# A change to a kernel

A Trainium2 kernel in raw Bass. Each change is traced through the code before it is run; then its result is given, and at the end why.

## The inputs

From the reference program:

~~~python
kernel_name = 'mk_audio_tower_d1_tok_audfeat4096_r4_b67b80'
~~~

The reference program's inputs, by name, type and shape:

~~~text
x: float32 [32, 256, 256]
L0_tok_W_proj: float32 [1024, 1024]
L0_tok_b_proj: float32 [1024]
L0_tok_ln_g: float32 [1024]
L0_tok_ln_b: float32 [1024]
L0_tok_W_wgen: float32 [1024, 40]
L0_tok_b_wgen: float32 [40]
L0_tok_W_ff: float32 [1024, 1024]
L0_tok_b_ff: float32 [1024]
L0_attn_w_qkv: float32 [1536, 1024]
L0_attn_b_qkv: float32 [1536]
L0_attn_w_o: float32 [1024, 512]
L0_attn_b_o: float32 [1024]
L0_ffn_up: float32 [16, 64, 256]
L0_ffn_down: float32 [16, 256, 64]
L0_ffn_perm: int32 [1024]
~~~

## The kernel

This version passes the check below. Parts that the changes do not touch are left out, as marked.

~~~python
import concourse.bass as bass
from concourse import mybir
from contextlib import ExitStack
BATCH, FRAMES, CHANNELS, STRIDE = 32, 256, 256, 4
SEQ = FRAMES // STRIDE
D = CHANNELS * STRIDE
TOKENS = BATCH * SEQ
P = 128
KB = D // P
N = 512
CH = TOKENS // N
TILES = N // P
TAPS, CONV_HEADS = 5, 8
LOGITS = TAPS * CONV_HEADS
PART = 512
HEAD = 64
PAIRS = PART // P
FF_HEADS, FF_IN, FF_MID = 16, 64, 256
FFB = 2 * FF_MID // P
# ... lines 20 to 25 left out
UNITS = TILES * CONV_HEADS
def audio_tower(nc, x_t, w_proj, w_ff, w_gen, w_qkv_t, w_o_t, up, down, vecs, b_gen, perm, *outs):
# ... lines 28 to 31 left out
    vals_s = nc.dram_tensor("vals_s", [CH, P, PAIRS * N], F32, kind="Internal").ap()
    h2_s = [nc.dram_tensor(f"h2_s{c}", [D, N], F32, kind="Internal").ap() for c in range(CH)]
    stat_s = nc.dram_tensor("stat_s", [2 * CH, 2, N], F32, kind="Internal").ap()
    band_s = nc.dram_tensor("band_s", [UNITS * BAND], F32, kind="Internal").ap()
    ctx = ExitStack()
    with ctx:
        base = (nc.sbuf_base + 63) // 64 * 64
        def place(name, shape, dt, at):
            return nc.alloc_sbuf_tensor_at(name, shape, dt, offset=base + at)
        def sem(name):
            return ctx.enter_context(nc.semaphore(name))
        KIB = 1024
        R1, R2, CONST = 0, 64 * KIB, 128 * KIB
        STAGE = CONST + 7 * KIB
        LNT = STAGE + 8 * KIB
        E = LNT + 10 * KIB
        ident = place("ident", [P, P], F32, CONST)
# ... lines 49 to 56 left out
        maskf = place("maskf", [P, P], F32, LNT)
# ... lines 58 to 66 left out
        wg_raw = place("wg_raw", [P, KB, LOGITS], F32, LNT + 6 * KIB)
        acc = place("acc", [P, N], F32, LNT)
        sq = place("sq", [P, 2, N], F32, LNT + 2 * KIB)
        vacc = place("vacc", [P, N], F32, LNT + 6 * KIB)
        rstd = place("rstd", [P, N], F32, LNT + 8 * KIB)
# ... lines 72 to 103 left out
        wk_h = place("wk_h", [P, KB, PART], F32R, R1 + 32 * KIB)
        wk_l = place("wk_l", [P, KB, PART], F32R, R1 + 48 * KIB)
        wv_h = place("wv_h", [P, KB, PART], F32R, R2)
        wv_l = place("wv_l", [P, KB, PART], F32R, R2 + 16 * KIB)
        wq_h = place("wq_h", [P, KB, PART], F32R, R2 + 32 * KIB)
        wq_l = place("wq_l", [P, KB, PART], F32R, R2 + 48 * KIB)
        xc_h = place("xc_h", [P, KB, N], F32R, E)
        xc_l = place("xc_l", [P, KB, N], F32R, E + 16 * KIB)
        qk_h = place("qk_h", [P, 2, N], F32R, E + 32 * KIB)
        qk_l = place("qk_l", [P, 2, N], F32R, E + 36 * KIB)
        pr = place("pr", [P, 2, N], F32, E + 40 * KIB)
        pt_h = place("pt_h", [P, 2, N], F32R, E + 44 * KIB)
        pt_l = place("pt_l", [P, 2, N], F32R, E + 48 * KIB)
        vo = place("vo", [P, N], F32, E + 52 * KIB)
        wo_h = place("wo_h", [P, PAIRS, D], F32R, R2)
        wo_l = place("wo_l", [P, PAIRS, D], F32R, R2 + 16 * KIB)
# ... lines 120 to 125 stand in the diff
        dn_h = place("dn_h", [P, KB * FFB, P], F32R, R1 + 32 * KIB)
        dn_l = place("dn_l", [P, KB * FFB, P], F32R, R1 + 48 * KIB)
        gt = place("gt", [P, FFB, N], F32, R2)
        g_h = place("g_h", [P, FFB, N], F32R, R2 + 8 * KIB)
        g_l = place("g_l", [P, FFB, N], F32R, R1)
        hg = place("hg", [P, 2 * KB, N], F32, R2 + 16 * KIB)
        dd = place("dd", [P, KB, N], F32, R2 + 48 * KIB)
        xd_h = place("xd_h", [P, KB, N], F32R, E)
        xd_l = place("xd_l", [P, KB, N], F32R, E + 16 * KIB)
        mtd = place("mtd", [P, N], F32, E + 48 * KIB)
        rtd = place("rtd", [P, N], F32, E + 50 * KIB)
        bank = [ctx.enter_context(nc.psum_tensor(f"bank{i}", [P, N], F32)) for i in range(8)]
        LN_BANK = 6
        const_ld = sem("const_ld")
        masks_ok = sem("masks_ok")
# ... lines 141 to 162 left out
        c_ld, xc_sc, xc_hi, xc_lo, xc_used = (sem(s) for s in ("c_ld", "xc_sc", "xc_hi", "xc_lo", "xc_used"))
        v_mm, v_hi, v_lo, qk_mm, qk_hi, qk_lo = (
            sem(s) for s in ("v_mm", "v_hi", "v_lo", "qk_mm", "qk_hi", "qk_lo"))
        s_mm, s_masked, s_max, s_sub, s_exp, s_sum, s_rec, s_norm = (
            sem(s) for s in ("s_mm", "s_masked", "s_max", "s_sub", "s_exp", "s_sum", "s_rec", "s_norm"))
        pt_mm, pt_hi, pt_lo, pv_mm, vo_ev, vo_st = (
            sem(s) for s in ("pt_mm", "pt_hi", "pt_lo", "pv_mm", "vo_ev", "vo_st"))
        vs_ld, vs_hi, vs_lo, vs_used, o_mm, o_ev = (
            sem(s) for s in ("vs_ld", "vs_hi", "vs_lo", "vs_used", "o_mm", "o_ev"))
# ... lines 172 to 177 left out
        def since(e, s, c, per, k):
            if isinstance(c, int):
                if c * per + k > 0:
                    e.wait_ge(s, c * per + k)
            else:
                e.wait_ge(s, c * per + k)
# ... lines 184 to 188 left out
        def released(e, c, k, blocks, used, done):
            if k < blocks - 1:
                since(e, used, c, blocks - 1, k + 1)
            else:
                since(e, done, c, 8, 8)
        def weight_units():
            units = []
            for half in range(2):
                for k in range(KB):
                    cols = slice(half * N, half * N + N)
                    units.append((w_proj[k * P:(k + 1) * P, cols], wp_h[:, k, cols], wp_l[:, k, cols], "v"))
            for half in range(2):
                for k in range(KB):
                    cols = slice(half * N, half * N + N)
                    units.append((w_ff[k * P:(k + 1) * P, cols], wf_h[:, k, cols], wf_l[:, k, cols], "g"))
# ... lines 204 to 209 left out
            for half in range(2):
                for k in range(PAIRS):
                    cols = slice(half * N, half * N + N)
                    units.append((w_o_t[k * P:(k + 1) * P, cols], wo_h[:, k, cols], wo_l[:, k, cols], "g"))
            for k in range(0, KB, 2):
                src = up[2 * k:2 * k + 4].rearrange("(a s) d m -> (s d) a m", s=2)
                units.append((src, up_h[:, k:k + 2, :], up_l[:, k:k + 2, :], "g"))
            for head in range(0, FF_HEADS, 4):
                src = down[head:head + 4].rearrange("h (b p) d -> p h b d", p=P)
                sl = slice(2 * head, 2 * head + 8)
                units.append((src, dn_h[:, sl, :], dn_l[:, sl, :], "g"))
            return units
        units = weight_units()
        U_PROJ, U_FF, U_V, U_QK, U_O, U_UP, U_DN, U_END = 0, 16, 32, 40, 56, 64, 68, 72
# ... lines 224 to 229 left out
        def unit_load(e, u):
            if u >= 4:
                who = 0 if units[u - 4][3] == "v" else 1
                e.wait_ge((w_lo_v, w_lo_g)[who], lo_before[who][u - 3])
            src = units[u][0]
            if u >= U_DN:
                for i in range(4):
                    e.dma_start(stage[:, u % 4, i * P:(i + 1) * P].rearrange("p (b d) -> p b d", b=2),
                                src[:, i]).then_inc(stage_ld[u % 4], 16)
            else:
                dst = stage[:, u % 4, :]
                if u >= U_UP:
                    for i in range(2):
                        for s in range(2):
                            e.dma_start(stage[64 * s:64 * s + 64, u % 4, i * FF_MID:(i + 1) * FF_MID],
                                        up[4 * (u - U_UP) + 2 * i + s]).then_inc(stage_ld[u % 4], 16)
                else:
                    e.dma_start(dst, src).then_inc(stage_ld[u % 4], 16)
# ... lines 248 to 262 left out
        def unit_hi(act, u):
            act.wait_ge(stage_ld[u % 4], slot_count(u))
            for i, (st, h, _) in enumerate(unit_views(u)):
                ins = act.activation(h, st, ACT.Copy)
            ins.then_inc(w_hi, 1)
        def unit_lo(e, u):
# ... lines 269 to 271 left out
            for i, (st, h, l) in enumerate(unit_views(u)):
                ins = e.tensor_tensor(l, st, h.bitcast(F32), ALU.subtract)
# ... lines 274 to 288 left out
        def ln_center_dve(v, L, k, src, dst):
            if k == 0:
                since(v, ln_mean, L, 1, 1)
            v.tensor_tensor(dst, src, bank[LN_BANK][:, :], ALU.subtract).then_inc(ln_d, 1)
# ... lines 293 to 321 left out
        def stat_copy_act(act, L, S):
# ... lines 323 to 325 left out
            act.activation(mean_t[:, :], bank[LN_BANK][:, :], ACT.Copy).then_inc(st_copied, 1)
        def stat_center_dve(v, L, S, k, src):
# ... lines 328 to 331 left out
            v.tensor_tensor(sq[:, k % 2, :], src, mean_t[:, :], ALU.subtract).then_inc(ln_d, 1)
# ... lines 333 to 338 left out
        def stat_var_pe(pe, L, S, b=LN_BANK):
# ... lines 340 to 350 left out
        def _(sp):
            for k in range(KB):
                unit_load(sp, U_PROJ + k)
# ... lines 354 to 358 left out
            for k in range(KB):
                unit_load(sp, U_PROJ + KB + k)
            sp.wait_ge(zero_ok, 1)
            sp.dma_start(band_s.rearrange("(p n) -> p n", p=P), zero[:, :]).then_inc(band_zeroed, 16)
            for u in range(U_FF, U_FF + 4):
                unit_load(sp, u)
# ... lines 365 to 401 left out
            def band_load(n):
# ... lines 403 to 407 left out
                src = band_s.rearrange("(u n) -> u n", u=UNITS)[:, TAPS - 1:TAPS - 1 + P * P]
                dst = band0 if n == 0 else band
                sp.dma_start(dst[:, :, :], src.rearrange("u (t n) -> t u n", t=P)).then_inc(band_ld, 16)
# ... lines 411 to 425 left out
            for u in range(U_FF + 4, U_V):
                unit_load(sp, u)
# ... lines 428 to 443 left out
            for c in range(CH):
# ... lines 445 to 447 left out
                    b_load(c + 2)
                if c == CH - 1:
                    for u in range(U_V, U_V + 4):
                        unit_load(sp, u)
                for m in range(KB):
                    if m == 2 and c + 1 < CH:
                        band_skew(c + 1)
                        band_load(c + 1)
                    ff_store(c, m)
                    if m == 5 and c == CH - 2:
                        sp.wait_ge(band_ld, 16 * CH)
                        c_load(0)
                    if m + 2 < KB:
                        res_load(c, m + 2)
            for u in range(U_V + 4, U_O):
# ... lines 463 to 473 stand in the diff
                elif c == 1:
                    sp.wait_ge(pv_mm, 8 * CH)
                else:
                    sp.wait_ge(ln_d, 8 * (2 * CH + c - 1))
                for g in range(2):
                    if c >= 2:
                        sp.wait_ge(o_st[c % 2][g], 16 * (c // 2))
                    sp.dma_start(h2[c % 2][:, 4 * g:4 * g + 4, :], h1_s[c, :, g * 4 * N:(g + 1) * 4 * N])\
                      .then_inc(o_ld[c % 2][g], 16)
            def vo_store(c, m):
                sp.wait_ge(vo_ev, 8 * c + 2 * m + 2)
                sp.dma_start(vals_s[c, :, m * N:(m + 1) * N], vo[:, :]).then_inc(vo_st, 16)
            c_load(1)
            for c in range(CH):
# ... lines 488 to 501 stand in the diff
            h2_load(1)
            def d_stat_load(n):
                sp.wait_ge(st_st, 32 * (CH + n + 1))
                if n > 0:
                    sp.wait_ge(xd_sc, 8 * n)
                sp.dma_start(mtd[:, :], stat_s[CH + n, 0].partition_broadcast(P)).then_inc(d_ld, 16)
                sp.dma_start(rtd[:, :], stat_s[CH + n, 1].partition_broadcast(P)).then_inc(d_ld, 16)
            for c in range(CH):
                if c + 1 < CH:
                    vs_load(c + 1)
                if c > 0:
                    stat_store(CH + c - 1, 0)
                for g in range(2):
                    sp.wait_ge(o_ev, 8 * c + 4 * g + 4)
                    sp.dma_start(h2_s[c][g * 4 * P:(g + 1) * 4 * P, :].rearrange("(k p) n -> p k n", p=P),
# ... lines 517 to 530 left out
        def _(g):
            for t, value in ((ident, 0.0), (mean_w, 1.0 / D), (eps, EPS), (valid, 1.0), (maskf, 1.0), (negs, OTHER)):
                g.memset(t[:, :], value).then_inc(masks_ok, 1)
            g.wait_ge(masks_ok, 6)
            g.affine_select(out=ident[:, :], in_=ident[:, :], compare_op=ALU.not_equal, fill=1.0, base=0,
# ... lines 536 to 549 left out
            def a_sum(c, ks):
                for k in ks:
# ... lines 552 to 582 left out
            for u in range(U_V, U_O):
                if units[u][3] == "g":
                    unit_lo(g, u)
            with g.Fori(1, CH) as n:
# ... lines 587 to 589 left out
                for k in range(KB):
                    g.tensor_tensor(dc[:, k, :], dc[:, k, :], rstd[:, :], ALU.mult).then_inc(xc_sc, 1)
            g.wait_ge(v_mm, 4 * CH)
            for u in range(U_O, U_UP):
# ... lines 594 to 604 left out
            def gather(n):
                for half in range(2):
                    g.wait_ge(o_st[n % 2][half], 16 * (n // 2 + 1))
                if n == 1:
                    g.wait_ge(o_mm, 8 * CH)
# ... lines 610 to 636 left out
        def _(act):
            act.dma_start(wg_raw[:, :, :], w_gen.rearrange("(k p) n -> p k n", p=P)).then_inc(wg_ok, 16)
            def a_high(c, k):
                since(act, a_ld[k], c, 16, 16)
                released(act, c - 1, k, KB, a_used, a_mm)
                act.activation(xa_h[:, k, :], xs[:, k, :], ACT.Copy).then_inc(a_hi, 1)
            for k in range(KB):
                unit_hi(act, U_PROJ + k)
                a_high(0, k)
            for k in range(KB):
                unit_hi(act, U_PROJ + KB + k)
            act.wait_ge(wg_ok, 16)
            act.activation(wg_h[:, :, :], wg_raw[:, :, :], ACT.Copy).then_inc(wg_ok, 1)
# ... lines 650 to 674 left out
            def y_base(n, k):
# ... lines 676 to 678 left out
                src, dst = (db0, yb0) if isinstance(n, int) and n == 0 else (db, yb)
                act.activation(dst[:, k, :], src[:, k, :], ACT.Identity,
                               bias=vec[:, LN_B + k:LN_B + k + 1]).then_inc(y_b, 1)
            def y_high(n, k):
                since(act, yr_used, n, 8, k - 1)
                src = db0 if isinstance(n, int) and n == 0 else db
                act.activation(yr_h[:, k % 2, :], src[:, k, :], ACT.Identity,
                               bias=vec[:, LN_B + k:LN_B + k + 1]).then_inc(yr_hi, 1)
            def gate_logits(n):
                since(act, yr_used, n, 8, 8)
                since(act, lgt_mm, n - 1, 1, 1)
                act.activation(lg[:, :], bank[7][0:LOGITS, :], ACT.Copy).then_inc(lg_ev, 1)
# ... lines 691 to 693 left out
            def turn_evac(n, h):
                since(act, yt_mm, n, 8, h + 1)
                since(act, cv_mm, n, 8, h - 1)
                act.activation(yt_h[:, h % 2, :], bank[YT_BANK + h % 2][:, :], ACT.Copy).then_inc(yt_hi, 1)
                since(act, at_mm, n, 8, h + 1)
                act.activation(ar_h[:, h % 2, :], bank[AT_BANK + h % 2][:, :], ACT.Copy).then_inc(ar_hi, 1)
            def conv_high(n, h):
                since(act, cv_mm, n, 8, h + 1)
                act.activation(cv_h[:, h, :], bank[CV_BANK + h % 2][:, :], ACT.Copy).then_inc(cv_hi, 1)
# ... lines 703 to 725 left out
            for u in range(U_FF, U_FF + 4):
                unit_hi(act, u)
# ... lines 728 to 737 left out
            for u in range(U_FF + 4, U_FF + 8):
                unit_hi(act, u)
# ... lines 740 to 743 left out
            def c_std(n):
                if isinstance(n, int) and n == 0:
                    last = lambda e: e.wait_ge(st_st, 32 * CH)
                else:
                    last = lambda e: since(e, xc_sc, n - 1, 8, 8)
                ln_std_act(act, n + CH, last)
            def xc_high(n, k):
                since(act, xc_sc, n, 8, k + 1)
                released(act, n - 1, k, KB, xc_used, qk_mm)
                act.activation(xc_h[:, k, :], dc[:, k, :], ACT.Copy).then_inc(xc_hi, 1)
            def b_step(c, ahead):
                first = isinstance(c, int) and c == 0
                for k in range(KB if ahead else 0):
                    y_base(c + 1, k)
                    y_high(c + 1, k)
                    if first:
                        unit_hi(act, U_FF + 8 + k)
# ... lines 761 to 780 left out
                    if h == CONV_HEADS:
                        ff_relu(c, 6)
                    if ahead and h > 0:
                        conv_high(c + 1, h - 1)
                ff_relu(c, 7)
            chunks(act, 0, CH - 1, lambda c: b_step(c, True))
            b_step(CH - 1, False)
            def c_softmax_exp(c, m):
                for j in range(2):
                    since(act, s_sub, c, 8, 2 * m + j + 1)
                    act.activation(pr[:, j, :], pr[:, j, :], ACT.Exp).then_inc(s_exp, 1)
            def c_qk(c, m):
                for i, b0 in ((0, B_Q), (1, B_K)):
                    since(act, qk_mm, c, 8, 2 * m + i + 1)
                    if i == 0:
# ... lines 796 to 806 stand in the diff
                    since(act, pv_mm, c, 8, 2 * m + j + 1)
                    if j == 0:
                        since(act, vo_st, c, 64, 16 * m)
                    act.activation(vo[rowsj, :], bank[7][rowsj, :], ACT.Identity,
                                   bias=vec[rowsj, B_V + m:B_V + m + 1]).then_inc(vo_ev, 1)
            for u in range(U_V, U_V + 16):
                unit_hi(act, u)
            def c_values(c, ts):
                for t in ts:
# ... lines 816 to 821 stand in the diff
            c_qk(0, 0)
            def c_step(c, ahead):
                later = not (isinstance(c, int) and c == 0)
                c_softmax_exp(c, 0)
                if later:
                    c_vals(c - 1, PAIRS - 1)
                    c_values(c, range(TILES))
                if ahead:
                    c_squares(c + 1)
                c_qk(c, 1)
                c_pt(c, 0)
                c_softmax_exp(c, 1)
# ... lines 834 to 845 stand in the diff
                    for k in range(KB):
                        xc_high(c + 1, k)
# ... lines 848 to 853 stand in the diff
                if ahead:
                    c_qk(c + 1, 0)
# ... lines 856 to 873 stand in the diff
            def xd_high(n, k):
                since(act, xd_sc, n, 8, k + 1)
                since(act, up_mm, n - 1, 32, 4 * k + 4)
                act.activation(xd_h[:, k, :], dd[:, k, :], ACT.Copy).then_inc(xd_hi, 1)
            for c in range(CH):
                if c > 0:
                    L = 2 * CH + c - 1
                    if c == 1:
                        act.wait_ge(vo_st, 64 * CH)
                    stat_copy_act(act, L, CH + c - 1)
                    for k in range(KB):
                        stat_square_act(act, L, k)
                if c + 1 < CH:
                    vs_high(c + 1, range(PAIRS - 1))
                if c > 0:
                    stat_std_act(act, L, VAR_BANK)
                if c + 1 < CH:
                    vs_high(c + 1, [PAIRS - 1])
# ... lines 892 to 895 left out
            def gelus(c, a):
                for i in range(FFB):
# ... lines 898 to 902 left out
                    act.activation(g_h[:, i, :], gt[:, i, :], ACT.Copy).then_inc(g_hi, 1)
# ... lines 904 to 921 left out
        def _(v):
            def a_low(c, k):
                since(v, a_hi, c, 8, k + 1)
                v.tensor_tensor(xa_l[:, k, :], xs[:, k, :], xa_h[:, k, :].bitcast(F32),
                                ALU.subtract).then_inc(a_lo, 1)
# ... lines 927 to 932 left out
            v.tensor_tensor(wg_l[:, :, :], wg_raw[:, :, :], wg_h[:, :, :].bitcast(F32), ALU.subtract).then_inc(wg_ok, 1)
# ... lines 934 to 943 left out
            def y_center(n, k):
# ... lines 945 to 947 left out
                v.tensor_tensor(t[:, k, :], t[:, k, :], mt[:, :], ALU.subtract).then_inc(y_cent, 1)
# ... lines 949 to 953 left out
            def y_prep(n, ks=range(KB)):
                for k in ks:
                    y_center(n, k)
                for k in ks:
                    y_scale(n, k)
            def y_low(n, k):
                since(v, y_b, n, 8, k + 1)
                since(v, yr_hi, n, 8, k + 1)
                src = yb0 if isinstance(n, int) and n == 0 else yb
                v.tensor_tensor(yr_l[:, k % 2, :], src[:, k, :], yr_h[:, k % 2, :].bitcast(F32),
                                ALU.subtract).then_inc(yr_lo, 1)
            def gates(n):
# ... lines 966 to 975 left out
                v.tensor_tensor(lg5[:, :, :], lg5[:, :, :], mx5[:, :].unsqueeze(2).to_broadcast(per),
                                ALU.subtract).then_inc(sm5, 1)
# ... lines 978 to 986 left out
            def turn_low(n, h):
                since(v, yt_hi, n, 8, h + 1)
                v.tensor_tensor(yt_l[:, h % 2, :], bank[YT_BANK + h % 2][:, :],
                                yt_h[:, h % 2, :].bitcast(F32), ALU.subtract).then_inc(yt_lo, 1)
                since(v, ar_hi, n, 8, h + 1)
                v.tensor_tensor(ar_l[:, h % 2, :], bank[AT_BANK + h % 2][:, :],
                                ar_h[:, h % 2, :].bitcast(F32), ALU.subtract).then_inc(ar_lo, 1)
            def conv_low(n, h):
                since(v, cv_hi, n, 8, h + 1)
                v.tensor_tensor(cv_l[:, h, :], bank[CV_BANK + h % 2][:, :],
                                cv_h[:, h, :].bitcast(F32), ALU.subtract).then_inc(cv_lo, 1)
# ... lines 998 to 1034 left out
            def c_scale_first():
                ln_rstd_dve(v, CH)
                v.wait_ge(ln_sq, 8 * CH + 8)
                for k in range(KB):
                    v.tensor_tensor(dc[:, k, :], dc[:, k, :], rstd[:, :], ALU.mult).then_inc(xc_sc, 1)
            def xc_low(n, k):
                since(v, xc_hi, n, 8, k + 1)
                since(v, xc_sc, n, 8, k + 1)
                v.tensor_tensor(xc_l[:, k, :], dc[:, k, :], xc_h[:, k, :].bitcast(F32),
                                ALU.subtract).then_inc(xc_lo, 1)
            def c_qk(c, m):
                for i, b0 in ((0, B_Q), (1, B_K)):
                    since(v, qk_hi, c, 8, 2 * m + i + 1)
                    v.scalar_tensor_tensor(out=qk_l[:, i, :], in0=bank[i][:, :],
                                           scalar=vec[:, b0 + m:b0 + m + 1], in1=qk_h[:, i, :].bitcast(F32),
                                           op0=ALU.add, op1=ALU.subtract).then_inc(qk_lo, 1)
            def c_softmax_in(c, m):
                for j in range(2):
# ... lines 1053 to 1058 left out
                                      negs[:, :].unsqueeze(1).to_broadcast([P, TILES, P])).then_inc(s_masked, 1)
                    since(v, s_masked, c, 8, i)
                    v.tensor_reduce(smax[:, j, :], view, AX.X, ALU.max).then_inc(s_max, 1)
                    since(v, s_max, c, 8, i)
                    since(v, pt_mm, c, 8, i - 2)
                    v.tensor_tensor(pr[:, j, :].rearrange("p (t n) -> p t n", t=TILES), view,
                                    smax[:, j, :].unsqueeze(2).to_broadcast([P, TILES, P]),
                                    ALU.subtract).then_inc(s_sub, 1)
            def c_softmax_out(c, m):
                for j in range(2):
                    i = 2 * m + j + 1
                    view = pr[:, j, :].rearrange("p (t n) -> p t n", t=TILES)
                    since(v, s_exp, c, 8, i)
                    v.tensor_reduce(ssum[:, j, :], view, AX.X, ALU.add).then_inc(s_sum, 1)
                    since(v, s_sum, c, 8, i)
                    v.reciprocal(ssum[:, j, :], ssum[:, j, :]).then_inc(s_rec, 1)
# ... lines 1075 to 1084 stand in the diff
            for k in range(KB):
                xc_low(0, k)
            for u in range(U_V, U_V + 16):
                if units[u][3] == "v":
                    unit_lo(v, u)
            def c_values(c, ts):
                for t in ts:
                    since(v, v_hi, c, 4, t + 1)
                    v.tensor_tensor(v_l[:, t, :], bank[t][:, :], v_h[:, t, :].bitcast(F32),
                                    ALU.subtract).then_inc(v_lo, 1)
            c_values(0, range(TILES))
            for u in range(U_V + 16, U_O):
# ... lines 1097 to 1102 stand in the diff
                c_softmax_out(c, 0)
                if later:
                    c_values(c, range(TILES))
                if ahead:
                    c_center(c + 1)
                c_qk(c, 1)
                c_pt(c, 0)
                c_softmax_in(c, 1)
                c_softmax_out(c, 1)
# ... lines 1112 to 1117 stand in the diff
                c_softmax_out(c, 2)
                if ahead:
                    for k in range(KB):
                        xc_low(c + 1, k)
                c_qk(c, 3)
                c_pt(c, 2)
                c_softmax_in(c, 3)
# ... lines 1125 to 1138 stand in the diff
                    v.wait_ge(o_mm, 8 * c + m + 1)
                    v.scalar_tensor_tensor(out=h2[c % 2][:, m, :], in0=bank[m][:, :],
                                           scalar=vec[:, B_O + m:B_O + m + 1], in1=h2[c % 2][:, m, :],
                                           op0=ALU.add, op1=ALU.add).then_inc(o_ev, 1)
            def o_center(c, ks):
                for k in ks:
                    stat_center_dve(v, 2 * CH + c, CH + c, k, h2[c % 2][:, k, :])
            def d_prep(n, ks):
                for k in ks:
                    if k == 0:
                        since(v, g_ld, n, 16 * KB, 16 * KB)
                        since(v, d_ld, n, 32, 32)
                    since(v, xd_lo, n - 1, 8, k + 1)
                    since(v, xd_hi, n - 1, 8, k + 1)
                    if isinstance(n, int):
                        dst, src, mean = dd[:, k, :], hg[:, hg_block(n) + k, :], mtd[:, :]
                    else:
                        dst, src, mean = dd[:, k:k + 1, :], hg[:, bass.ds(hg_block(n) + k, 1), :], mtd[:, :].unsqueeze(1)
                    v.tensor_tensor(dst, src, mean, ALU.subtract).then_inc(d_cent, 1)
                for k in ks:
                    since(v, d_cent, n, 8, k + 1)
                    v.tensor_tensor(dd[:, k, :], dd[:, k, :], rtd[:, :], ALU.mult).then_inc(xd_sc, 1)
            def xd_low(n, k):
                since(v, xd_sc, n, 8, k + 1)
# ... lines 1163 to 1169 stand in the diff
                o_evac(c, A_GROUPS[0])
                if c > 0:
                    o_center(c - 1, range(4, KB))
                o_evac(c, A_GROUPS[1])
                if c + 1 < CH:
                    o_low(c + 1, range(PAIRS - 1))
                else:
                    d_prep(0, range(4, KB))
                o_evac(c, A_GROUPS[2])
                if c + 1 < CH:
                    o_low(c + 1, [PAIRS - 1])
                if c > 0:
                    stat_recip_dve(v, 2 * CH + c - 1)
                if c == CH - 2:
                    d_prep(0, range(4))
            xd_low(0, 0)
            xd_low(0, 1)
            def d_add(c, a):
                since(v, g_used, c, 32, 4 * a + 4)
                if isinstance(c, int):
                    dst, src = hg[:, hg_block(c) + a, :], bank[4 + a % 2][:, :]
                else:
                    dst, src = hg[:, bass.ds(hg_block(c) + a, 1), :], bank[4 + a % 2][:, :].unsqueeze(1)
                v.tensor_tensor(dst, src, dst, ALU.add).then_inc(d_ev, 1)
            def d_step(c, ahead):
                first = isinstance(c, int) and c == 0
                for a in range(KB):
                    for i in range(FFB):
                        since(v, g_hi, c, 32, 4 * a + i + 1)
                        v.tensor_tensor(g_l[:, i, :], gt[:, i, :], g_h[:, i, :].bitcast(F32),
                                        ALU.subtract).then_inc(g_lo, 1)
# ... lines 1201 to 1218 left out
        def _(pe):
            def a_group(c, g, k):
# ... lines 1221 to 1229 left out
                for m in ms:
                    cols = slice(m * P, (m + 1) * P)
                    mm = split3(pe, bank[m][:, :], (wp_h[:, k, cols], wp_l[:, k, cols]),
                                (xa_h[:, k, :], xa_l[:, k, :]), k == 0, k == KB - 1)
                    if k == KB - 1:
                        mm.then_inc(a_mm, 1)
                if g == 2 and k < KB - 1:
                    mm.then_inc(a_used, 1)
# ... lines 1238 to 1253 left out
            def gate_block(n, k):
# ... lines 1255 to 1260 left out
                mm = split3(pe, bank[7][0:LOGITS, :], (wg_h[:, k, :], wg_l[:, k, :]),
                            (yr_h[:, k % 2, :], yr_l[:, k % 2, :]), k == 0, k == KB - 1)
                mm.then_inc(yr_used, 1)
            def gate_turn(n):
                for t in range(TILES):
                    mm = pe.transpose(bank[gate_turn_bank(n)][:, t * LOGITS:(t + 1) * LOGITS],
                                      lg[:, t * P:(t + 1) * P], ident[0:LOGITS, 0:LOGITS])
                mm.then_inc(lgt_mm, 1)
            def turn(n, h):
# ... lines 1270 to 1279 left out
                for t in range(TILES):
                    mm = pe.transpose(bank[YT_BANK + h % 2][:, t * P:(t + 1) * P], y[:, h, t * P:(t + 1) * P],
                                      ident[:, :])
                mm.then_inc(yt_mm, 1)
# ... lines 1284 to 1287 left out
                for t in range(TILES):
                    mm = pe.transpose(bank[AT_BANK + h % 2][:, t * P:(t + 1) * P], b[:, t * CONV_HEADS + h, :],
                                      ident[:, :])
                mm.then_inc(at_mm, 1)
            def conv(n, h):
# ... lines 1293 to 1298 left out
                for t in range(TILES):
                    cols = slice(t * P, (t + 1) * P)
                    mm = split3(pe, bank[CV_BANK + h % 2][:, cols], (yt_h[:, h % 2, cols], yt_l[:, h % 2, cols]),
                                (ar_h[:, h % 2, cols], ar_l[:, h % 2, cols]), True, True)
                mm.then_inc(cv_mm, 1)
            def ff_group(c, g, k):
# ... lines 1305 to 1309 left out
                for m in ms:
                    cols = slice(m * P, (m + 1) * P)
                    mm = split3(pe, bank[m][:, :], (wf_h[:, k, cols], wf_l[:, k, cols]),
                                (cv_h[:, k, :], cv_l[:, k, :]), k == 0, k == KB - 1)
                    if k == KB - 1:
                        mm.then_inc(ff_mm, 1)
# ... lines 1316 to 1375 left out
            def c_values(c, ts):
                if isinstance(c, int) and c == 0:
                    pe.wait_ge(ff_ev, 8 * CH)
                elif 2 in ts:
                    since(pe, pt_lo, c - 1, 8, 8)
                else:
                    since(pe, qk_lo, c, 8, 2)
                for k in range(KB):
# ... lines 1384 to 1386 left out
                    for t in ts:
                        cols = slice(t * P, (t + 1) * P)
                        mm = split3(pe, bank[t][:, :], (xc_h[:, k, cols], xc_l[:, k, cols]),
                                    (wv_h[:, k, :], wv_l[:, k, :]), k == 0, k == KB - 1)
                        if k == KB - 1:
                            mm.then_inc(v_mm, 1)
            def c_qk(c, m, beside=None):
# ... lines 1394 to 1398 left out
                cols = slice(m * P, (m + 1) * P)
                for k in range(KB):
# ... lines 1401 to 1404 left out
                    for i, (wh, wl) in enumerate(((wq_h, wq_l), (wk_h, wk_l))):
                        mm = split3(pe, bank[i][:, :], (wh[:, k, cols], wl[:, k, cols]),
                                    (xc_h[:, k, :], xc_l[:, k, :]), k == 0, k == KB - 1)
                        if k == KB - 1:
                            mm.then_inc(qk_mm, 1)
                    if m == PAIRS - 1 and k < KB - 1:
                        mm.then_inc(xc_used, 1)
                    if beside and k == 3:
                        beside()
            def c_scores(c, m):
                since(pe, qk_lo, c, 8, 2 * m + 2)
                for j in range(2):
                    since(pe, s_sub, c, 8, 2 * m + j - 1)
                    r = slice(HEAD * j, HEAD * j + HEAD)
                    for t in range(TILES):
                        cols = slice(t * P, (t + 1) * P)
# ... lines 1421 to 1427 stand in the diff
                        since(pe, v_lo, c, 4, 4)
# ... lines 1429 to 1435 stand in the diff
                    since(pe, pt_lo, c, 8, 2 * m + j + 1)
                    since(pe, vo_ev, c, 8, 2 * m + j)
                    since(pe, v_lo, c, 4, 4)
                    for t in range(TILES):
                        cols = slice(t * P, (t + 1) * P)
                        pair = slice(m * P, (m + 1) * P)
                        mm = split3(pe, bank[7][:, cols], (v_h[:, t, pair], v_l[:, t, pair]),
                                    (pt_h[:, j, cols], pt_l[:, j, cols]), True, True)
                    mm.then_inc(pv_mm, 1)
            def c_step(c, ahead):
                later = not (isinstance(c, int) and c == 0)
                c_scores(c, 0)
                if later:
                    c_values(c, (0, 1))
                    c_mix(c - 1, 3)
                    c_values(c, (2, 3))
                if ahead:
                    ln_mean_pe(pe, c + 1 + CH)
                c_qk(c, 1)
                c_turn(c, 0)
                c_scores(c, 1)
                c_qk(c, 2, (lambda: ln_var_pe(pe, c + 1 + CH)) if ahead else None)
                c_mix(c, 0)
                c_turn(c, 1)
                c_scores(c, 2)
                c_qk(c, 3)
                c_mix(c, 1)
                c_turn(c, 2)
# ... lines 1464 to 1476 stand in the diff
                    wait_units(pe, U_O + PAIRS * g + k + 1)
                if k == 0 and c > 0:
                    pe.wait_ge(o_ev, 8 * (c - 1) + ms[-1] + 1)
                if k == 0 and g == 1 and c > 1:
                    pe.wait_ge(ln_std, 2 * CH + c - 1)
                if k == 0 and g == 2 and c > 0:
                    pe.wait_ge(st_copied, CH + c)
                if g == 0:
                    since(pe, vs_lo, c, 4, k + 1)
                for m in ms:
                    cols = slice(m * P, (m + 1) * P)
                    mm = split3(pe, bank[m][:, :], (wo_h[:, k, cols], wo_l[:, k, cols]),
                                (vs_h[:, k, :], vs_l[:, k, :]), k == 0, k == PAIRS - 1)
                    if k == PAIRS - 1:
# ... lines 1491 to 1499 stand in the diff
                            pe.wait_ge(o_ev, 8 * c)
                            stat_mean_pe(pe, 2 * CH + c - 1)
                        if c > 0 and (g, k) == (2, 3):
                            pe.wait_ge(o_ev, 8 * c + VAR_BANK + 1)
                            stat_var_pe(pe, 2 * CH + c - 1, CH + c - 1, VAR_BANK)
            def ff_up(c, a, i):
                j, blk = i // 2, i % 2
                if i == 0:
                    since(pe, xd_lo, c, 8, a + 1)
                since(pe, gelu_ok, c, 32, 4 * a + i - 3)
                r = slice(FF_IN * j, FF_IN * (j + 1))
                cols = slice(blk * P, (blk + 1) * P)
                mm = split3(pe, bank[i][:, :], (up_h[r, a, cols], up_l[r, a, cols]),
                            (xd_h[r, a, :], xd_l[r, a, :]), True, True)
                mm.then_inc(up_mm, 1)
            def ff_down(c, a, i):
# ... lines 1516 to 1518 left out
                mm = split3(pe, bank[4 + a % 2][:, :], (dn_h[:, FFB * a + i, :], dn_l[:, FFB * a + i, :]),
                            (g_h[:, i, :], g_l[:, i, :]), i == 0, i == FFB - 1)
                mm.then_inc(g_used, 1)
# ... lines 1522 to 1525 left out
                            ff_up(c, a + 1, i)
                        elif ahead:
                            ff_up(c + 1, 0, i)
                        ff_down(c, a, i)
                    if isinstance(c, int) and c == 0 and a == 0:
                        stat_mean_pe(pe, 3 * CH - 1)
                if isinstance(c, int) and c == 0:
                    stat_var_pe(pe, 3 * CH - 1, 2 * CH - 1)
            pe.wait_ge(o_ev, 8 * CH)
            pe.wait_ge(ln_std, 3 * CH - 1)
            wait_units(pe, U_END)
            for i in range(FFB):
                ff_up(0, 0, i)
            chunks(pe, 0, CH - 1, lambda c: d_step(c, True))
            d_step(CH - 1, False)
A_GROUPS = [(0, 1, 2), (3, 4, 5), (6, 7)]
# ... lines 1542 to 1548 stand in the diff
XD_SPLIT = {4: (0, 1), 5: (2, 3), 6: (4, 5), 7: (6, 7)}
def hg_block(n):
    return (n + 1) % 2 * KB
def gate_turn_bank(n):
    return 0 if isinstance(n, int) and n == 0 else 7
def kernel(**inputs):
    import numpy as np
    import concourse.bacc as bacc
    from concourse.bass_utils import run_bass_kernel_spmd
    a = {k: np.asarray(v) for k, v in inputs.items()}
    def cols(v):
        return v.reshape(-1, P).T
    arrays = {
        "x_t": a["x"].reshape(TOKENS, D).T,
        "w_proj": a["L0_tok_W_proj"],
        "w_ff": a["L0_tok_W_ff"],
# ... lines 1565 to 1569 left out
        "vecs": np.concatenate([cols(a["L0_tok_b_proj"]), cols(a["L0_tok_ln_g"]), cols(a["L0_tok_ln_b"]),
                                cols(a["L0_tok_b_ff"]), cols(a["L0_attn_b_o"]), cols(a["L0_attn_b_qkv"])], axis=1),
        "b_gen": a["L0_tok_b_wgen"],
        "perm": cols(a["L0_ffn_perm"]),
# ... lines 1574 to 1586 left out
~~~

## The check

Each version is built for the chip and then run in the instruction-level simulator with its race detector on. The run must end, and the outputs must be finite and agree with the reference within bounds. A version can fail by a data race, a semaphore race, a deadlock, NaN or inf, wrong values, a read of memory that it has not written, or a refusal by the build. The simulator fills memory that was never written with NaN and refuses most reads of bytes that still belong to an earlier tile. The race detector takes semaphore waits and drains, with what follows from them, as order. Queue order serves between TensorE's matmuls and transposes, except in the row-tile case below; on another engine it does not order a compute instruction's write after an earlier compute instruction's read, whatever the distance. It also counts as data races, when nothing orders them, two engines on one PSUM bank and 32-partition quadrant, reads included; two matmuls from different row tiles of one tiling mode into one bank and quadrant; and two Pool instructions in which different Q7 cores both read or both write the same 16 partitions, the cores being counted from each operand's start partition. A wait on an engine's compute instruction covers its earlier compute instructions. Most reads of SBUF or PSUM bytes last written under another tensor's name are refused, padding included.

## Change 1, to the kernel above

~~~diff
--- before.py
+++ after.py
@@ -120,6 +120,7 @@
         vs_h = place("vs_h", [P, PAIRS, N], F32R, R1)
         vs_l = place("vs_l", [P, PAIRS, N], F32R, R1 + 8 * KIB)
         vs = place("vs", [P, PAIRS, N], F32, E + 16 * KIB)
+        vs0 = place("vs0", [P, PAIRS, N], F32, LNT)
         h2 = [place(f"h2_{i}", [P, KB, N], F32, E + 32 * i * KIB) for i in range(2)]
         up_h = place("up_h", [P, KB, FF_MID], F32R, R1 + 16 * KIB)
         up_l = place("up_l", [P, KB, FF_MID], F32R, R1 + 24 * KIB)
@@ -463,11 +464,11 @@
                 unit_load(sp, u)
             def vs_load(c):
                 if c == 0:
-                    sp.wait_ge(qk_mm, 8 * CH)
+                    sp.wait_ge(xc_sc, 8 * CH)
                 else:
                     sp.wait_ge(vs_lo, 4 * c)
                 sp.wait_ge(vo_st, 16 * 4 * (c + 1))
-                sp.dma_start(vs[:, :, :], vals_s[c]).then_inc(vs_ld, 16)
+                sp.dma_start((vs0 if c == 0 else vs)[:, :, :], vals_s[c]).then_inc(vs_ld, 16)
             def h2_load(c):
                 if c == 0:
                     sp.wait_ge(qk_mm, 8 * CH)
@@ -488,14 +489,15 @@
                 if c + 1 == CH:
                     for u in range(U_O, U_O + 4):
                         unit_load(sp, u)
+                    vs_load(0)
                 for m in range(PAIRS):
                     if m == PAIRS - 1 and c + 2 < CH:
                         c_load(c + 2)
                     vo_store(c, m)
-                    if c + 1 == CH:
-                        unit_load(sp, U_O + 4 + m)
+                    if c + 1 == CH and m < 2:
+                        unit_load(sp, U_O + 4 + 2 * m)
+                        unit_load(sp, U_O + 5 + 2 * m)
                         if m == 1:
-                            vs_load(0)
                             h2_load(0)
             for u in range(U_UP, U_END):
                 unit_load(sp, u)
@@ -796,11 +798,11 @@
                         since(act, s_mm, c, 8, 2 * m)
                     act.activation(qk_h[:, i, :], bank[i][:, :], ACT.Identity,
                                    bias=vec[:, b0 + m:b0 + m + 1]).then_inc(qk_hi, 1)
-            def c_pt(c, m):
+            def c_pt(c, m, banks=PT_BANK):
                 for j in range(2):
                     since(act, pt_mm, c, 8, 2 * m + j + 1)
                     since(act, pv_mm, c, 8, 2 * m + j - 1)
-                    act.activation(pt_h[:, j, :], bank[PT_BANK[j]][:, :], ACT.Copy).then_inc(pt_hi, 1)
+                    act.activation(pt_h[:, j, :], bank[banks[j]][:, :], ACT.Copy).then_inc(pt_hi, 1)
             def c_vals(c, m):
                 for j in range(2):
                     rowsj = slice(HEAD * j, HEAD * j + HEAD)
@@ -816,6 +818,12 @@
                     since(act, v_mm, c, 4, t + 1)
                     since(act, pv_mm, c - 1, 8, 8)
                     act.activation(v_h[:, t, :], bank[t][:, :], ACT.Copy).then_inc(v_hi, 1)
+            def vs_high(c, ks):
+                for k in ks:
+                    since(act, vs_ld, c, 16, 16)
+                    released(act, c - 1, k, PAIRS, vs_used, o_mm)
+                    src = vs0 if c == 0 else vs
+                    act.activation(vs_h[:, k, :], src[:, k, :], ACT.Copy).then_inc(vs_hi, 1)
             c_values(0, range(TILES))
             for u in range(U_V + 16, U_O):
                 unit_hi(act, u)
@@ -834,12 +842,11 @@
                 if not ahead:
                     for u in range(U_O, U_O + 4):
                         unit_hi(act, u)
+                    vs_high(0, range(PAIRS))
                 if ahead:
                     c_std(c + 1)
                 c_qk(c, 2)
                 c_vals(c, 0)
-                if not ahead:
-                    unit_hi(act, U_O + 4)
                 c_pt(c, 1)
                 c_softmax_exp(c, 2)
                 if ahead:
@@ -848,6 +855,7 @@
                 c_qk(c, 3)
                 c_vals(c, 1)
                 if not ahead:
+                    unit_hi(act, U_O + 4)
                     unit_hi(act, U_O + 5)
                 c_pt(c, 2)
                 c_softmax_exp(c, 3)
@@ -856,18 +864,12 @@
                 c_vals(c, 2)
                 if not ahead:
                     unit_hi(act, U_O + 6)
-                c_pt(c, 3)
+                    unit_hi(act, U_O + 7)
+                c_pt(c, 3, PT_BANK if ahead else PT_LAST)
                 if not ahead:
                     c_vals(c, 3)
-                    unit_hi(act, U_O + 7)
-            def vs_high(c, ks):
-                for k in ks:
-                    since(act, vs_ld, c, 16, 16)
-                    released(act, c - 1, k, PAIRS, vs_used, o_mm)
-                    act.activation(vs_h[:, k, :], vs[:, k, :], ACT.Copy).then_inc(vs_hi, 1)
             chunks(act, 0, CH - 1, lambda c: c_step(c, True))
             c_step(CH - 1, False)
-            vs_high(0, range(PAIRS))
             act.wait_ge(dn_zero, 2)
             for u in range(U_UP, U_END):
                 unit_hi(act, u)
@@ -1075,10 +1077,10 @@
                     since(v, s_rec, c, 8, i)
                     v.tensor_tensor(view, view, ssum[:, j, :].unsqueeze(2).to_broadcast([P, TILES, P]),
                                     ALU.mult).then_inc(s_norm, 1)
-            def c_pt(c, m):
+            def c_pt(c, m, banks=PT_BANK):
                 for j in range(2):
                     since(v, pt_hi, c, 8, 2 * m + j + 1)
-                    v.tensor_tensor(pt_l[:, j, :], bank[PT_BANK[j]][:, :], pt_h[:, j, :].bitcast(F32),
+                    v.tensor_tensor(pt_l[:, j, :], bank[banks[j]][:, :], pt_h[:, j, :].bitcast(F32),
                                     ALU.subtract).then_inc(pt_lo, 1)
             c_center(0)
             c_scale_first()
@@ -1097,6 +1099,12 @@
                 if units[u][3] == "v":
                     unit_lo(v, u)
             c_qk(0, 0)
+            def o_low(c, ks):
+                for k in ks:
+                    since(v, vs_hi, c, 4, k + 1)
+                    src = vs0 if c == 0 else vs
+                    v.tensor_tensor(vs_l[:, k, :], src[:, k, :], vs_h[:, k, :].bitcast(F32),
+                                    ALU.subtract).then_inc(vs_lo, 1)
             def c_step(c, ahead):
                 later = not (isinstance(c, int) and c == 0)
                 c_softmax_in(c, 0)
@@ -1112,6 +1120,8 @@
                 if ahead:
                     since(v, ln_std, c + 1 + CH, 1, 1)
                     v.reciprocal(rstd[:, :], rstd[:, :]).then_inc(ln_rstd, 1)
+                else:
+                    o_low(0, range(PAIRS))
                 c_qk(c, 2)
                 c_pt(c, 1)
                 c_softmax_in(c, 2)
@@ -1125,14 +1135,9 @@
                 c_softmax_out(c, 3)
                 if ahead:
                     c_qk(c + 1, 0)
-                c_pt(c, 3)
+                c_pt(c, 3, PT_BANK if ahead else PT_LAST)
             chunks(v, 0, CH - 1, lambda c: c_step(c, True))
             c_step(CH - 1, False)
-            def o_low(c, ks):
-                for k in ks:
-                    since(v, vs_hi, c, 4, k + 1)
-                    v.tensor_tensor(vs_l[:, k, :], vs[:, k, :], vs_h[:, k, :].bitcast(F32),
-                                    ALU.subtract).then_inc(vs_lo, 1)
             def o_evac(c, ms):
                 for m in ms:
                     v.wait_ge(o_ld[c % 2][m // 4], 16 * (c // 2 + 1))
@@ -1163,7 +1168,6 @@
                 since(v, xd_hi, n, 8, k + 1)
                 v.tensor_tensor(xd_l[:, k, :], dd[:, k, :], xd_h[:, k, :].bitcast(F32),
                                 ALU.subtract).then_inc(xd_lo, 1)
-            o_low(0, range(PAIRS))
             for c in range(CH):
                 if c > 0:
                     o_center(c - 1, range(4))
@@ -1421,7 +1425,7 @@
                         mm = split3(pe, bank[4 + j][:, cols], (qk_h[r, 0, cols], qk_l[r, 0, cols]),
                                     (qk_h[r, 1, cols], qk_l[r, 1, cols]), True, True)
                     mm.then_inc(s_mm, 1)
-            def c_turn(c, m):
+            def c_turn(c, m, banks=PT_BANK):
                 for j in range(2):
                     since(pe, s_norm, c, 8, 2 * m + j + 1)
                     if m == 0 and j == 0:
@@ -1429,7 +1433,7 @@
                     since(pe, pt_lo, c, 8, 2 * m + j - 1)
                     for t in range(TILES):
                         cols = slice(t * P, (t + 1) * P)
-                        mm = pe.transpose(bank[PT_BANK[j]][:, cols], pr[:, j, cols], ident[:, :])
+                        mm = pe.transpose(bank[banks[j]][:, cols], pr[:, j, cols], ident[:, :])
                     mm.then_inc(pt_mm, 1)
             def c_mix(c, m):
                 for j in range(2):
@@ -1464,13 +1468,12 @@
                 c_scores(c, 3)
                 if ahead:
                     c_qk(c + 1, 0)
-                c_mix(c, 2)
-                c_turn(c, 3)
+                    c_mix(c, 2)
+                    c_turn(c, 3)
             c_values(0, range(TILES))
             c_qk(0, 0)
             chunks(pe, 0, CH - 1, lambda c: c_step(c, True))
             c_step(CH - 1, False)
-            c_mix(CH - 1, 3)
             def o_group(c, g, k):
                 ms = A_GROUPS[g]
                 if c == 0 and g < 2:
@@ -1491,9 +1494,19 @@
                         mm.then_inc(o_mm, 1)
                 if g == 2 and k < PAIRS - 1:
                     mm.then_inc(vs_used, 1)
+            c_mix(CH - 1, 2)
+            for k in range(PAIRS):
+                o_group(0, 0, k)
+            pe.wait_ge(vo_ev, 8 * CH - 2)
+            c_turn(CH - 1, 3, PT_LAST)
+            pe.wait_ge(s_sub, 8 * CH)
+            for k in range(PAIRS):
+                o_group(0, 1, k)
+            pe.wait_ge(pt_lo, 8 * CH)
+            c_mix(CH - 1, 3)
             pe.wait_ge(vo_ev, 8 * CH)
             for c in range(CH):
-                for g in range(3):
+                for g in range(2 if c == 0 else 0, 3):
                     for k in range(PAIRS):
                         o_group(c, g, k)
                         if c > 0 and (g, k) == (0, 2):
@@ -1542,7 +1555,7 @@
 YT_BANK, AT_BANK, CV_BANK = 0, 2, 4
 GATES_AT = [{0: (0,), 1: (1, 2), 2: (3, 4), 3: (5, 6), 4: (7,)}, {4: (0, 1), 5: (2, 3), 6: (4, 5), 7: (6, 7)}]
 TURN_AFTER = [6, 8]
-PT_BANK = [2, 3]
+PT_BANK, PT_LAST = (2, 3), (6, 7)
 VAR_BANK = 3
 XD_PREP = {3: (0, 1), 4: (2, 3), 5: (4, 5), 6: (6, 7)}
 XD_FIRST = {0: (2, 3), 1: (4, 5), 2: (6, 7)}
~~~

### Trace

1. The hunks, in order.
 - `vs0` is placed at LNT, [P,4,512] F32.
 - `vs_load(0)` now waits `xc_sc` at 8*CH instead of `qk_mm`, and its target is `vs0`.
 - SP issues `vs_load(0)` after `unit_load` of U_O..U_O+3; the loads of U_O+4..7 go two at a time after `vo_store` 0 and 1; `h2_load(0)` stays at m == 1.
 - ACT: `c_pt` gets `banks`; `vs_high` moves up and reads `vs0` for c == 0; `vs_high(0)` moves into the last `c_step`; `unit_hi` of U_O+4 and U_O+7 move.
 - DVE: `c_pt` gets `banks`; `o_low` moves up, with `o_low(0)` in the last `c_step`.
 - PE: `c_turn` gets `banks`; the last `c_mix(2)`, `c_turn(3)`, `c_mix(3)` are interleaved with `o_group(0,0)` and `o_group(0,1)`; the main loop starts at g = 2 for c = 0.
 - `PT_LAST` = (6, 7).

2. Constants: SEQ = 64, D = 1024, TOKENS = 2048, so KB = 8, CH = 4, TILES = 4, PAIRS = 4. `vs0` takes 4*512*4 = 8 KiB, LNT to LNT+8 KiB. That covers exactly `acc` (0-2), `sq` (2-6) and `vacc` (6-8); `rstd` at 8-10 KiB is untouched. No space grows.

3. Is `acc`, `sq` or `vacc` still live when the DMA writes `vs0`? `c_scale_first` gives 8 to `xc_sc` and Pool gives 8 for each n = 1..3, total 32 = 8*CH. The last Pool multiply uses the reciprocal of chunk 3. DVE's `v.reciprocal(rstd...)` waits `ln_std`, whose ACT instruction takes the variance that `ln_var_pe` makes. Mean and squares come before that on the same chain. The accumulating lines are left out, but a chunk-3 variance cannot precede its own inputs. Nothing printed uses the three names again until the stat phase.

4. Does the stat phase write `sq` before `vs0` has been read? `stat_center_dve` writes `sq` first in `o_center(0, ...)` at c = 1. Its mean comes from `stat_mean_pe`, issued after `pe.wait_ge(o_ev, 8 * c)`, that is 8. `o_ev` 8 follows `o_mm`, which follows `vs_lo` 4, which follows `vs_hi` 4. Both readers of `vs0` therefore precede the ACT copy into `mean_t`, which the centring needs. The exact wait is in lines 328-331, left out.

5. Who writes `vs0` before its first read? The DMA of `vals_s[0]`, after `vo_st` 64, the four stores of chunk 0. `vo` is a single buffer: ACT waits `vo_st` c*64 + 16*m before each rewrite, so no second store is in flight to fill the count. `vs_high(0)` waits `vs_ld` 16; `o_low(0)` waits `vs_hi`. Reads and writes use the name `vs0`.

6. The removed `qk_mm` wait protected `xc_l`, which `vs` overlays at E+16 KiB. The first write of `vs` is now `vs_load(1)`. SP has by then passed `h2_load(0)`, whose `sp.wait_ge(qk_mm, 8 * CH)` remains, so every matmul read of `xc_l` is over. `vs_ld` 32 cannot be met early, since `vs_load(1)` waits `vs_lo` 4.

7. `vs_h` and `vs_l` lie at R1..R1+16 KiB, and are now written during step 3. Which phase-C tensor lives there? E is full to E+54 KiB, R2 holds wv and wq, R1+32..64 KiB holds wk. `dc` (16 KiB) and `v_h`, `v_l` (8 KiB each) plausibly fill R1..R1+32 KiB; their places are in left-out lines. If `dc` is first, its last readers are `xc_high(3)` on ACT and `xc_low(3)` on DVE, both in step 2. ACT's `s_sub` waits in step 3 cover that DVE work before `vs_high(0)`, and `o_low(0)` follows by `vs_hi`. If `v_h` were first, `c_mix` would be damaged. The printed lines do not decide it.

8. Banks for `o_group(0,0)`: 0, 1, 2. Banks 0 and 1 last held `c_qk(3,3)`; `c_scores(3,3)` waits `qk_lo` 32, so ACT and DVE are done. Bank 2 held `c_turn(3,2)`; `c_mix(3,2)` waits `pt_lo` 24+4+2 = 30, which covers ACT through `pt_hi`. Clean.

9. `c_turn(3,3)` to banks 6 and 7: `vo_ev` 30 means `c_vals(3,2)` has read bank 7. Bank 6 was last read for the chunk-3 layer norm; the `s_norm` wait on step-3 DVE work covers DVE's centring and, through `ln_std`, ACT. ACT and DVE `c_pt` use the same `PT_LAST` when not ahead, so the three engines agree.

10. `o_group(0,1)`: banks 3, 4, 5. Bank 3 is freed by `pt_lo` 30. Banks 4 and 5 hold scores that DVE reads until the subtraction; `pe.wait_ge(s_sub, 8 * CH)` is 32, the last one. The wait also separates the 64-row score matmuls from the new writes. The Trainium skill's PSUM page says two engines on one bank and quadrant collide; no pair remains here.

11. `c_mix(3,3)` writes bank 7 after `pt_lo` 32, so both transposed halves have left banks 6 and 7. Its j = 1 waits `vo_ev` 31. `o_group(0,2)` on banks 6 and 7 follows `vo_ev` 32. Accumulating groups in banks 0-5 are not touched by the interleaved transposes, so no `first_mm` clears a partial sum in another bank, as the PSUM page has it.

12. Can the new order deadlock? SP: loads U_O..+3 (needing older units), `vs_load(0)` (`xc_sc` 32 from step 2), `vo_store(3,0)` (`vo_ev` 26), loads +4 and +5, `vo_store(3,1)` (28), loads +6 and +7, `h2_load(0)`, `vo_store(3,2)`. ACT reaches `c_vals(3,1)` before `unit_hi(U_O+4)`, and `c_vals(3,2)` before +6. Each needs only earlier stores. PE issues `c_mix(3,2)` before `o_group(0,0)`, so `vo_ev` 30 is reachable; `o_group(0,0)` needs units U_O..+3 only. `o_group(0,1)` needs +4..+7, issued on ACT before `c_pt(3,3)`. DVE's `o_low(0)` waits on ACT work that precedes `c_qk(3,2)`. No cycle.

13. Counts: `o_mm` goes 3, 6, 8 in m order; `vs_used` still comes from g = 2 alone; `vs_lo` is 4 after chunk 0. `o_group` and `vs_high` are defined before use, and `c == 0` meets a Python integer in every call.

14. Forecast: no ordering fault appears in the printed lines. The riskiest new access is the write of `vs_h` and `vs_l` into R1 while chunk 3 still mixes values, resting on unseen placements; the next is the transposes into banks 6 and 7, closed by `pe.wait_ge(vo_ev, 8 * CH - 2)`. A pass is expected.

Verdict before the run: it passes the check (chance of passing: 79 in 100).

### Result

The version passed the check.

## Why change 1 passed

A near version failed with a data race:

~~~text
PsumBankConflict: PSUM bank conflict (core 0): PE WRITE(bank7) and the earlier Activation READ(bank7) both use PSUM bank 7, partitions 0-31, and nothing orders them: the earlier instruction is Activation instruction #584 and engine PE is only synchronized with Activation instructions through #583.
Prior Instruction I-3061 : ACT Activation wait:S[pv_mm]>=30 out=[dt.float32r@pt_h_116_set+512:[[1024, 128], [1, 512]]] in=[dt.float32@bank7_set:[[512, 128], [1, 512]], 0, 1, 0] func=ActivationFunctionType.Copy  update:S[pt_hi]++1
[cut]
~~~

From that version to this one:

~~~diff
--- before.py
+++ after.py
@@ -1503,4 +1503,5 @@
             for k in range(PAIRS):
                 o_group(0, 1, k)
+            pe.wait_ge(pt_lo, 8 * CH)
             c_mix(CH - 1, 3)
             pe.wait_ge(vo_ev, 8 * CH)
~~~

The near version breaks on bank 7 at the end of the last chunk. `c_turn(CH - 1, 3, PT_LAST)` puts the j = 0 transposes in bank 6 and the j = 1 transposes in bank 7, and `c_mix(CH - 1, 3)` then writes bank 7.

Inside `c_mix`, `since(pe, pt_lo, c, 8, 2 * m + j + 1)` asks at j = 0 for 24 + 6 + 0 + 1 = 31. That covers the ACT and DVE reads of bank 6 only. The j = 1 reads of bank 7 are covered by 32. The added `pe.wait_ge(pt_lo, 8 * CH)` waits for 32 before the first write.

The near version differs only by that line. Its message names the PE write of bank 7 and ACT instruction #584, a read of bank 7 into `pt_h_116_set+512`, with PE synchronized only through #583. The reader's wait `S[pv_mm]>=30` is 24 + 2 * 3 + 1 - 1, so it is `c_pt` at m = 3, j = 1.

The rule comes from the check and the message: two engines on one PSUM bank and quadrant need an order. The Trainium skill's PSUM page makes it a hardware error with damaged data; on a chip this is not run. Before change 1 the transposes used banks 2 and 3, apart from bank 7.

The trace in hindsight. The forecast was right. Step 11 decided it: it ties the write of bank 7 to `pt_lo` 32. It did not show that the wait inside `c_mix` reaches only 31 at j = 0, and step 14 ranked other places above this one.

Step 2 is false in "covers exactly `acc` (0-2), `sq` (2-6) and `vacc` (6-8)": `maskf` is placed at `LNT` and `wg_raw` at `LNT + 6 * KIB`, also inside `vs0`'s 8 KiB. The recounted sums in the other steps hold.

Step 7 guessed what fills R1, and steps 3 and 4 rested partly on left-out lines. The pass shows that the checker found no fault there; it does not print those placements.

To carry over. When a change moves one stage's PSUM output into the bank that the next stage writes, check that the wait before the first write covers the readers of every half, since a per-half count sized for the old banks can be one short.
